# Last batch's tail reworked: feature sum seeded from the float32r split, output bias folded into x and the clamp, and Pool's accumulate of x for the batch before it moved

A Trainium2 kernel in raw Bass, reviewed for correctness before it was run.

## The reference

~~~python
import numpy as np
import jax
import jax.numpy as jnp
def _softmax(x, axis=-1):
    return jax.nn.softmax(x, axis=axis)
def _gelu(x):
    return jax.nn.gelu(x, approximate=True)
def _silu(x):
    return jax.nn.silu(x)
def _sigmoid(x):
    return jax.nn.sigmoid(x)
def _layernorm(x, axis=-1, eps=1e-05):
    m = jnp.mean(x, axis=axis, keepdims=True)
    v = jnp.var(x, axis=axis, keepdims=True)
    return (x - m) / jnp.sqrt(v + eps)
def _scatter_add(tgt, idx, src, axis=0):
    return tgt.at[idx].add(src)
def _segment_sum(src, seg, n):
    return jax.ops.segment_sum(src, seg, n)
kernel_name = 'mk_cond_seq_d1_seqx_r2_a43de0'
def setup_inputs(seed: int=0):
    np.random.seed(seed)
    _w = jnp.asarray
    def _rec_inputs():
        import jax
        import jax.numpy as jnp
        _rk = jax.random.key(seed)
        x = 1.648e-05 + 1 * jax.random.normal(jax.random.fold_in(_rk, 1), (16, 512, 512), jnp.float32)
        _lenS = 512 - jax.random.randint(jax.random.fold_in(_rk, 7), (16,), 0, max(1, 512 // 4) + 1, jnp.int32)
        _lenS2 = 512 - jax.random.randint(jax.random.fold_in(_rk, 8), (16,), 0, max(1, 512 // 4) + 1, jnp.int32)
        cond_1024 = 0.00191187 + 0.999416 * jax.random.normal(jax.random.fold_in(_rk, 11), (16, 512), jnp.float32)
        _validS = jnp.arange(512)[None, :] < _lenS[:, None]
        _validS2 = jnp.arange(512)[None, :] < _lenS2[:, None]
        _causal = jnp.tril(jnp.ones((512, 512), dtype=bool))
        mask_BxSxSx11_ik0 = jnp.where(jnp.ones((16, 512, 512, 11), dtype=bool), 0, 1).astype(jnp.int32)
        return (x, cond_1024, mask_BxSxSx11_ik0)
    x, cond_1024, mask_BxSxSx11_ik0 = _rec_inputs()
    def _L0_cond_setup():
        import jax, jax.numpy as jnp
        import numpy as np
        NONGT = 20
        H = 16
        NEG = -9000000000000000.0
        def _gat_attention(self_feat, cond_adj, label_bias, Wq, bq, Wk, bk, Wout, bout):
            B, N, F = self_feat.shape
            ng = min(NONGT, N)
            dh = F // H
            kv = self_feat[:, :ng]
            qh = (self_feat @ Wq.T + bq).reshape(B, N, H, dh)
            kh = (kv @ Wk.T + bk).reshape(B, ng, H, dh)
            aff = jnp.einsum('bnhd,bmhd->bnhm', qh, kh) * (1.0 / np.sqrt(dh))
            mask = cond_adj[:, :, None, :] > 0
            aff = jnp.where(mask, aff, NEG) + label_bias[:, :, None, :]
            w = jax.nn.softmax(aff, axis=-1)
            out_t = jnp.einsum('bnhm,bmf->bnhf', w, kv)
            out = jnp.einsum('bnhf,hgf->bnhg', out_t, Wout) + bout.reshape(H, F // H)
            return out.reshape(B, N, F)
        def _forward(v, q, adj, W_self, b_self, w_bias, b_bias, Wq, bq, Wk, bk, Wout, bout):
            adj_f = adj.astype(jnp.float32)
            exp_v = v
            row_zero = exp_v.sum(-1) == 0
            q_exp = jnp.where(row_zero[..., None], 0.0, q[:, None, :])
            vcq = jnp.concatenate([exp_v, q_exp], axis=-1)
            self_feat = vcq @ W_self.T + b_self
            output = self_feat
            for d in range(2):
                A = adj_f if d == 0 else jnp.swapaxes(adj_f, 1, 2)
                A = A[:, :, :NONGT, :]
                cond = A.sum(-1)
                vb = A @ w_bias + b_bias
                output = output + _gat_attention(self_feat, cond, vb, Wq[d], bq[d], Wk[d], bk[d], Wout[d], bout[d])
            rel = jax.nn.relu(output)
            return exp_v + rel
        key = jax.random.key(seed)
        ks = jax.random.split(key, 8)
        B, N, L, F, Q = (128, 36, 11, 512, 512)
        IN = F + Q
        s = 0.02
        return {'v': jax.random.normal(ks[0], (B, N, F), jnp.float32), 'q': jax.random.normal(ks[1], (B, Q), jnp.float32), 'adj': jax.random.randint(ks[2], (B, N, N, L), 0, 2, jnp.int32), 'W_self': jax.random.normal(ks[3], (F, IN), jnp.float32) * s, 'b_self': jnp.zeros((F,), jnp.float32), 'w_bias': jax.random.normal(ks[4], (L,), jnp.float32) * s, 'b_bias': jnp.zeros((), jnp.float32), 'Wq': jax.random.normal(ks[5], (2, F, F), jnp.float32) * s, 'bq': jnp.zeros((2, F), jnp.float32), 'Wk': jax.random.normal(ks[6], (2, F, F), jnp.float32) * s, 'bk': jnp.zeros((2, F), jnp.float32), 'Wout': jax.random.normal(ks[7], (2, H, F // H, F), jnp.float32) * s, 'bout': jnp.zeros((2, F), jnp.float32)}
    _L0_cond_all = _L0_cond_setup()
    _L0_cond_in = {k: v for k, v in _L0_cond_all.items() if k in ('W_self', 'b_self', 'w_bias', 'b_bias', 'Wq', 'bq', 'Wk', 'bk', 'Wout', 'bout')}
    del _L0_cond_all
    return {'x': x, 'cond_1024': cond_1024, 'mask_BxSxSx11_ik0': mask_BxSxSx11_ik0, 'L0_cond_W_self': _L0_cond_in['W_self'], 'L0_cond_b_self': _L0_cond_in['b_self'], 'L0_cond_w_bias': _L0_cond_in['w_bias'], 'L0_cond_b_bias': _L0_cond_in['b_bias'], 'L0_cond_Wq': _L0_cond_in['Wq'], 'L0_cond_bq': _L0_cond_in['bq'], 'L0_cond_Wk': _L0_cond_in['Wk'], 'L0_cond_bk': _L0_cond_in['bk'], 'L0_cond_Wout': _L0_cond_in['Wout'], 'L0_cond_bout': _L0_cond_in['bout']}
def reference(x, cond_1024, mask_BxSxSx11_ik0, L0_cond_W_self, L0_cond_b_self, L0_cond_w_bias, L0_cond_b_bias, L0_cond_Wq, L0_cond_bq, L0_cond_Wk, L0_cond_bk, L0_cond_Wout, L0_cond_bout):
    import jax
    import jax.numpy as jnp
    def _L0_cond_ref(v, q, adj, W_self, b_self, w_bias, b_bias, Wq, bq, Wk, bk, Wout, bout):
        import jax, jax.numpy as jnp
        import numpy as np
        NONGT = 20
        H = 16
        NEG = -9000000000000000.0
        def _gat_attention(self_feat, cond_adj, label_bias, Wq, bq, Wk, bk, Wout, bout):
            B, N, F = self_feat.shape
            ng = min(NONGT, N)
            dh = F // H
            kv = self_feat[:, :ng]
            qh = (self_feat @ Wq.T + bq).reshape(B, N, H, dh)
            kh = (kv @ Wk.T + bk).reshape(B, ng, H, dh)
            aff = jnp.einsum('bnhd,bmhd->bnhm', qh, kh) * (1.0 / np.sqrt(dh))
            mask = cond_adj[:, :, None, :] > 0
            aff = jnp.where(mask, aff, NEG) + label_bias[:, :, None, :]
            w = jax.nn.softmax(aff, axis=-1)
            out_t = jnp.einsum('bnhm,bmf->bnhf', w, kv)
            out = jnp.einsum('bnhf,hgf->bnhg', out_t, Wout) + bout.reshape(H, F // H)
            return out.reshape(B, N, F)
        def _forward(v, q, adj, W_self, b_self, w_bias, b_bias, Wq, bq, Wk, bk, Wout, bout):
            adj_f = adj.astype(jnp.float32)
            exp_v = v
            row_zero = exp_v.sum(-1) == 0
            q_exp = jnp.where(row_zero[..., None], 0.0, q[:, None, :])
            vcq = jnp.concatenate([exp_v, q_exp], axis=-1)
            self_feat = vcq @ W_self.T + b_self
            output = self_feat
            for d in range(2):
                A = adj_f if d == 0 else jnp.swapaxes(adj_f, 1, 2)
                A = A[:, :, :NONGT, :]
                cond = A.sum(-1)
                vb = A @ w_bias + b_bias
                output = output + _gat_attention(self_feat, cond, vb, Wq[d], bq[d], Wk[d], bk[d], Wout[d], bout[d])
            rel = jax.nn.relu(output)
            return exp_v + rel
        return _forward(v, q, adj, W_self, b_self, w_bias, b_bias, Wq, bq, Wk, bk, Wout, bout)
    x = _L0_cond_ref(x, cond_1024, mask_BxSxSx11_ik0, L0_cond_W_self, L0_cond_b_self, L0_cond_w_bias, L0_cond_b_bias, L0_cond_Wq, L0_cond_bq, L0_cond_Wk, L0_cond_bk, L0_cond_Wout, L0_cond_bout)
    return x
_drawn_inputs = setup_inputs
def setup_inputs(seed=0):
    import zlib
    import numpy as np
    out = dict(_drawn_inputs(seed))
    spreads = {'L0_cond_b_self': (0.0, 0.1),
     'L0_cond_bq': (0.0, 0.1),
     'L0_cond_bk': (0.0, 0.1),
     'L0_cond_bout': (0.0, 0.1)}
    factors = {}
    for name, (base, spread) in spreads.items():
        noise = np.random.default_rng([zlib.crc32(name.encode()), seed]).standard_normal(out[name].shape)
        drawn = base * np.exp(spread * noise) if base else spread * noise
        out[name] = jnp.asarray(drawn.astype(out[name].dtype))
    for name, factor in factors.items():
        out[name] = (out[name] * factor).astype(out[name].dtype)
    return out
~~~

## The kernel before

This version passed the check below.

Parts that the change does not touch are left out, as marked.

~~~python
from contextlib import ExitStack
import concourse.bass as bass
import numpy as np
from concourse import mybir
F32 = mybir.dt.float32
F32R = mybir.dt.float32r
I32 = mybir.dt.int32
ALU = mybir.AluOpType
ACT = mybir.ActivationFunctionType
AX_X = mybir.AxisListType.X
P = 128
F = 512
FC = F // P
N = 512
T = N // P
M = 20
L = 11
H = 16
DH = F // H
D = 2
H4 = P // DH
HG = H // H4
GD = HG * D
BLK = H4 * M
S = GD * BLK
SH = S // 2
QG = HG * H4
MA = 16
MR = M - MA
WC = HG + 1
XL = 2
FL = 1
G2 = HG // 2
GU = FC * G2
LG = 3
GB = 3
VD = 2 * H4 * D
NEG = -9000000000000000.0
SCALE = 1.0 / np.sqrt(DH)
def build(nc, B, a, out):
    KV = B * M
    VB_ROWS = (P // M) * M
    v_chunks = [(r, min(VB_ROWS, KV - r)) for r in range(0, KV, VB_ROWS)]
    with ExitStack() as ctx:
        def sb(name, shape, dt=F32, stack=ctx):
            return stack.enter_context(nc.sbuf_tensor(name, shape, dt))
        def sem(name):
            return ctx.enter_context(nc.semaphore(name))
        gen = ctx.enter_context(nc.psum_tensor("gen", [P, 2, 512], F32))
        aff = ctx.enter_context(nc.psum_tensor("aff", [P, 2, 2, 512], F32))
        tp = ctx.enter_context(nc.psum_tensor("tp", [P, 2, 512], F32))
        w1h, w1l = sb("w1h", [P, FC, F], F32R), sb("w1l", [P, FC, F], F32R)
        wq = sb("wq", [P, HG, D, F])
        ident = sb("ident", [P, P])
        wb = sb("wb", [P, L + 1])
        qb = sb("qb", [P, FC, B])
        bself = sb("bself", [P, FC])
        nz = sb("nz", [P, N])
        vrc, pmask = sb("vrc", [P, DH]), sb("pmask", [P, HG])
        bosum = sb("bosum", [P, HG])
        bqc, bqp = sb("bqc", [P, GD]), sb("bqp", [P, GD])
        x = sb("x", [P, FC, N])
        z1 = sb("z1", [P, T, S])
        xn = sb("xn", [P, 2, F])
        rsum, nzc = sb("rsum", [P, T]), sb("nzc", [P, T])
        bd = sb("bd", [P, GD, GB, 2, M])
        msk = sb("msk", [P, T, D, M, L], I32)
        prod = sb("prod", [P, T, D * M, L + 1])
        bx = sb("bx", [P, T, D, M])
        cond = sb("cond", [P, T, D * M])
        one = sb("one", [P, T])
        cb = sb("cb", [P, S])
        khc = sb("khc", [P, GB, GD, M])
# ... lines 74 to 76 left out
        def slots(*held):
            made = {}
            for k in range(max(len(h) for h in held)):
                with ExitStack() as own:
                    for n, h in enumerate(held):
# ... lines 82 to 114 left out
        xn0 = z1_flat.rearrange("p (t f) -> p t f", t=T)
        vsb = z1_flat.rearrange("p (s h d g e) -> p s h d g e", s=2, h=H4, d=D, g=HG)
        sfh, sfl = sb("sfh", [P, FC, N], F32R), sb("sfl", [P, FC, N], F32R)
        sff = [sb("sff0", [P, FC, N])]
        gh, gl = sb("gh", [P, GB, FC, S], F32R), sb("gl", [P, GB, FC, S], F32R)
        z = [sb("z0", [P, T, S]), z1]
        zr = sb("zr", [P, T, P])
        sff.append(sb("sff1", [P, FC, N]))
        sff.append(sb("sff2", [P, FC, N]))
        va = sb("va", [P, HG, DH])
        vr = sb("vr", [P, HG, DH])
        kh_dram = nc.dram_tensor("kh_scratch", (P, B * GD * M), F32, kind="Internal").ap()
        c_dram = nc.dram_tensor("c_scratch", (B, S), F32, kind="Internal").ap()
        v_dram = nc.dram_tensor("v_scratch", (H4 * D, B, M, HG * DH), F32, kind="Internal").ap()
        nz_dram = nc.dram_tensor("nz_scratch", (B, N), F32, kind="Internal").ap()
        s_small, s_late, s_q_in, s_w2, s_kvx = sem("small_in"), sem("small_late_in"), sem("q_in"), sem("w2_in"), sem("kvx_in")
        s_w1 = [sem("w1_in0"), sem("w1_in1"), sem("w1_in2"), sem("w1_in3")]
        s_wk = [sem("wk_in0"), sem("wk_in1"), sem("wk_in2"), sem("wk_in3")]
        s_wo, s_wq, s_id = sem("wo_in"), sem("wq_in"), sem("ident_in")
        s_zero, s_w1h, s_w1l, s_kvh, s_kvl = sem("zeroed"), sem("w1_high"), sem("w1_low"), sem("kvx_high"), sem("kvx_low")
        s_wkh, s_wkl, s_woh, s_wol = sem("wk_high"), sem("wk_low"), sem("wo_high"), sem("wo_low")
        s_onesr, s_one, s_q, s_qrow, s_qt, s_qb = (sem("ones_set"), sem("one_set"), sem("q_ready"), sem("q_rows"),
                                                    sem("q_transposed"), sem("qb_done"))
        s_kvs, s_kvq = sem("kv_sums"), sem("kv_query")
        s_sfk, s_sfkf, s_sfkh, s_sfkl = sem("kv_feat"), sem("kv_feat_full"), sem("kv_feat_high"), sem("kv_feat_low")
        s_kp, s_k, s_cp, s_c4 = sem("k_ready"), sem("k_done"), sem("bqk_ready"), sem("bqk_done")
        s_bqp, s_bqd, s_bh, s_bl = sem("bq_with_bself"), sem("bq_blocks"), sem("bqk_high"), sem("bqk_low")
        s_vp, s_vc, s_bo = sem("v_ready"), sem("v_copied"), sem("bout_sum")
        s_cst, s_vst = sem("bqk_stored"), [sem("v_stored0"), sem("v_stored1"), sem("v_stored2")]
        s_xin = sem("x_in")
        s_out = [sem("out_stored0"), sem("out_stored1"), sem("out_stored2")]
        s_kst = [sem("kh_stored0"), sem("kh_stored1")]
        s_mskin, s_khin, s_cin, s_vin = sem("mask_in"), sem("kh_in"), sem("bqk_in"), sem("v_in")
        s_xn0, s_xnin, s_rsum, s_nzc, s_nzst, s_nzin = (sem("rows0_in"), sem("rows_in"), sem("row_sums"), sem("nonzero_rows"), sem("nonzero_stored"),
                                                 sem("nonzero_in"))
        s_xh, s_xl, s_xl1 = sem("x_high_done"), sem("x_low_done"), sem("x_low_done1")
        s_sf, s_sfq, s_sfh, s_sfl, s_sfl2 = (sem("sf_ready"), sem("sf_query_added"), sem("sf_high_done"), sem("sf_low_done"),
                                              sem("sf_low_done2"))
        s_sfd = sem("sf_low_part")
# ... lines 154 to 158 left out
        s_tp, s_wt, s_wt3 = sem("transposed"), sem("wt_copied"), sem("last_wt_copied")
        s_vr, s_pv, s_u, s_relu, s_ya, s_y = (sem("v_rest_done"), sem("attn_ready"), sem("sum_sf_done"),
                                        sem("relu_done"), sem("x_added"), sem("out_done"))
        s_sub3, s_w3, s_bs, s_y3 = sem("last_shifted"), sem("last_weights_done"), sem("last_bosum_added"), sem("last_out_done")
# ... lines 163 to 171 left out
        SMALL = 3
        LATE = 5
        WARM = 11
        XP = 2
        KEYS = (3, 3, 3, 1)
# ... lines 177 to 181 left out
        def key_bank(g):
            return (gen if g % 4 < 2 else tp)[:, g % 2, 0:KV]
        def pv_bank(b, h):
            if b == B - 1:
                return aff[:, h // 2, h % 2, :]
# ... lines 187 to 191 left out
        LAST_ORDER = (1, 2, 0, 3, 4)
# ... lines 193 to 195 left out
        def last_tp(c):
            return chunk(B - 1, LAST_ORDER.index(c) + 1)
        def x_lows(n, c):
            if n == 0:
                return s_xl, c + 1
# ... lines 201 to 215 left out
        def _(sp):
# ... lines 217 to 245 left out
            sp.dma_start(kvx[:], a["kvx"]).then_inc(s_kvx, 16)
            sp.dma_start(ident[:], a["ident"]).then_inc(s_id, 16)
            for c in range(FC):
                sp.dma_start(w1raw[:, c], a["w1T"][:, c]).then_inc(s_w1[c], 16)
            for dst, src in ((bself, "bself"), (bkc, "bkc"), (bo, "bo")):
                sp.dma_start(dst[:], a[src]).then_inc(s_small, 16)
            for c in range(FC):
                sp.dma_start(wkT[:, c], a["wkT"][:, c]).then_inc(s_wk[c], 16)
            sp.dma_start(woT[:], a["woT"]).then_inc(s_wo, 16)
            load_x(0)
            sp.dma_start(xn0, a["xn"][0]).then_inc(s_xn0, 16)
            sp.dma_start(wq[:], a["wq"]).then_inc(s_wq, 16)
            sp.dma_start(bsrow[:], a["bself_row"].to_broadcast([P, F])).then_inc(s_late, 16)
            for dst, src in ((bqc, "bqc"), (bqd, "heads"), (wb, "wb"), (pmask, "pmask")):
# ... lines 260 to 291 left out
            store_values(2)
            sp.wait_ge(s_sfl, FL)
            load_nonzero(1)
            sp.wait_ge(s_neg, 6)
# ... lines 296 to 299 left out
            def store_out(b):
                sp.wait_ge(s_ya, b * 16 + 16)
                sp.dma_start(out[bass.ds(b, 1)].rearrange("o p c n -> p (o c n)"),
                             sff[b % 3][:].rearrange("p c n -> p (c n)")).then_inc(s_out[b % 3], 16)
            def batch(b, slot, i, ahead):
                if b in starts[:-1]:
                    sp.wait_ge(s_bd, group(b) + 1)
# ... lines 307 to 310 left out
                if ahead == 2:
                    for c in (FC - 2, FC - 1):
                        sp.wait_ge(*x_lows(b + 1, c))
                    if b == 0:
                        sp.wait_ge(*x_lows(1, XP - 1))
                    load_x(b + 2)
                    sp.wait_ge(s_rsum, b * 2 + 5)
# ... lines 318 to 323 left out
                if ahead == 2:
                    store_nonzero(b + 2)
                    load_rows(b + 3, 0)
                    sp.wait_ge(s_sfl, (b + 2) * FL)
                    load_nonzero(b + 2)
                if ahead >= 1:
                    sp.wait_ge(s_pv, b * HG + HG)
                    load_v(b + 1)
                else:
                    for j in (1, 2, 0, 3):
                        if j == 0:
                            sp.wait_ge(s_y, 1)
                        else:
                            sp.wait_ge(s_y3, j)
                        sp.dma_start(out[b, :, j], sff[b % 3][:, j, :]).then_inc(s_out[b % 3], 16)
                    for k in range(3):
                        stored = len(range(k, B, 3))
# ... lines 341 to 343 left out
        def _(pe):
# ... lines 345 to 357 left out
            def query_columns():
                pe.wait_ge(s_id, 16)
                pe.wait_ge(s_qrow, 1)
                for f in range(FC):
# ... lines 362 to 431 left out
            def self_feat(n, f, between=None):
# ... lines 433 to 437 left out
                for c in range(FC):
                    if f == 0:
                        pe.wait_ge(*x_lows(n, c))
                    mm = parts(gen[:, f % 2, :], (w1h[:, c, cols], w1l[:, c, cols]), (xh[:, c, :], xl[:, c, :]), c == 0, c == FC - 1)
                    if c == FC - 1:
                        mm.then_inc(s_sf, 1)
                    if between is not None and c == KEYS[f]:
                        for k in range(G2):
                            key_products(between, G2 * f + k)
            def key_products(pair, u, first=False):
                f, k = u // G2, u % G2
                if u == 0:
# ... lines 450 to 472 left out
            def scores(b, slot, pair, tiles):
                for t in tiles:
                    if b > 0 or t >= 2:
                        pe.wait_ge(s_z, b * T + (t - 1))
                    for f in range(FC):
# ... lines 478 to 481 left out
                        if t == 0 and f < FC - FL:
                            pe.wait_ge(s_sfl2, b * (FC - FL) + (f + 1))
                        elif t == 0:
                            pe.wait_ge(s_sfl, b * FL + FL)
                        sh, sl = sfh[:, f, t * P:(t + 1) * P], sfl[:, f, t * P:(t + 1) * P]
                        for i, (s, g) in enumerate(((sh, gh), (sh, gl), (sl, gh))):
# ... lines 488 to 504 left out
            def last_transposes(b, slot, t):
                for c in LAST_ORDER[:WC - 1]:
# ... lines 507 to 511 left out
                    elif c == 0:
                        pe.wait_ge(s_wr, b * T + T)
                        src = zr[:, t, :]
                    else:
                        pe.wait_ge(s_w3, 1 if c <= 2 else 2)
                        src = z[1 - slot][:, t, (c - 1) * P:c * P]
                    mm = nc.tensor.transpose(wt_bank(b, c)[:, t * P:(t + 1) * P], src, ident[:])
                    if t == T - 1:
                        mm.then_inc(s_tp, 1)
            def last_chunk(b, slot):
                pe.wait_ge(*last_wt(1))
                pe.wait_ge(s_w3, 2)
                for t in range(T):
                    src = z[slot if t < T - 1 else 1 - slot]
                    mm = nc.tensor.transpose(wt_bank(b, WC - 1)[:, t * P:(t + 1) * P], src[:, t, (WC - 2) * P:(WC - 1) * P], ident[:])
                mm.then_inc(s_tp, 1)
            def start_sum(b, slot, j):
                pe.wait_ge(s_z, b * T + (T - 1 if j < 2 else T + j - 2))
                pe.wait_ge(s_bs, j + 1)
                nc.tensor.matmul(pv_bank(b, j), ident[:], sff[b % 3][:, j, :], start=True, stop=False)
            def attend_rest(b, slot):
                pe.wait_ge(s_vr, b + 1)
                if b < B - 1:
                    pe.wait_ge(s_wt, chunk(b, WC))
                    pe.wait_ge(s_sfl, (b + 1) * FL + FL)
                else:
                    pe.wait_ge(*last_wt(0))
                for h in range(H4):
                    r = slice(h * DH, (h + 1) * DH)
                    nc.tensor.matmul(pv_bank(b, h), vr[r].rearrange("p j e -> p (j e)"), wt(b, 0)[r], start=(b < B - 1), stop=False)
            def attend(b, chunks):
                if b == B - 1:
                    for j in chunks:
                        pe.wait_ge(*last_wt(j + 1))
                for h in range(H4):
                    r = slice(h * DH, (h + 1) * DH)
                    for j in chunks:
                        mm = nc.tensor.matmul(pv_bank(b, h)[j * DH:(j + 1) * DH], va[r, j, :], wt(b, j + 1)[r], start=False, stop=True)
                    if chunks[-1] == HG - 1:
                        mm.then_inc(s_pv, 1)
# ... lines 552 to 575 left out
            values(2, 1)
            def batch(b, slot, i, ahead):
                n = b + 1
                pair = next_group(b)
# ... lines 580 to 611 left out
        def _(act):
            def x_high(n):
                act.wait_ge(s_xin, n * 16 + 16)
                for c in range(FC):
                    nc.scalar.activation(xh[:, c, :], x[:, c, :], ACT.Copy).then_inc(s_xh, 1)
            def row_sums(n, half, count):
                act.wait_ge(s_xnin, count)
# ... lines 619 to 622 left out
            def edge_terms(n):
                act.wait_ge(s_cond, n + 1)
                nc.scalar.activation(cond[:], cond[:], ACT.Relu).then_inc(s_neg, 1)
                act.wait_ge(s_neg, n * 3 + 1)
                nc.scalar.activation(cond[:], cond[:], ACT.Relu, scale=-1.0, bias=one[:, 0:1]).then_inc(s_neg, 1)
                act.wait_ge(s_neg, n * 3 + 2)
                nc.scalar.activation(prod[:, :, :, L], cond[:], ACT.Identity, scale=NEG, bias=wb[:, L:L + 1]).then_inc(s_neg, 1)
            def labels(n, some):
                for l in some:
                    last = nc.scalar.activation(prod[:, :, :, l], msk[:, :, :, :, l].rearrange("p t d m -> p t (d m)"), ACT.Copy, scale=wb[:, l:l + 1])
                last.then_inc(s_prod, 1)
            def sf_high(n, slot, f):
                act.wait_ge(s_sfq, n * FC + (f + 1))
                nc.scalar.activation(sfh[:, f, :], sff[n % 3][:, f, :], ACT.Copy).then_inc(s_sfh, 1)
            def k_blocks(pair):
                act.wait_ge(s_khin, pair * 16 + 16)
                for h in range(H4):
                    r = slice(h * DH, (h + 1) * DH)
                    last = nc.scalar.activation(bd[r, :, 0:sizes[pair], h % 2, :], khc[r, 0:sizes[pair]].rearrange("p b g m -> p g b m"), ACT.Copy)
                last.then_inc(s_bd, 1)
            def evict_g(pair, u):
                act.wait_ge(s_g, pair * GU + (u + 1))
                for r in range(2):
                    hi = nc.scalar.activation(g_part(gh, pair, u, r), g_bank(pair, u, r), ACT.Copy)
                hi.then_inc(s_gh, 1)
            def evict_wt(b, c):
                act.wait_ge(s_tp, last_tp(c) if b == B - 1 else chunk(b, c + 1))
                if b == B - 1 and c == LAST_ORDER[0]:
                    act.wait_ge(s_wr, b * T + T)
                nc.scalar.activation(wt(b, c), wt_bank(b, c).rearrange("p (t q) -> p t q", t=T), ACT.Copy).then_inc(s_wt, 1)
            def relu(b, slot, j):
                act.wait_ge(s_u, b * HG + (j + 1))
                nc.scalar.activation(sff[b % 3][:, j, :], sff[b % 3][:, j, :], ACT.Relu, bias=bosum[:, j:j + 1]).then_inc(s_relu, 1)
            def add_bosum(b, slot, j):
                if j == 0:
                    act.wait_ge(s_sfl2, (b + 1) * (FC - FL))
                    act.wait_ge(s_sfl, (b + 1) * FL)
                nc.scalar.activation(sff[b % 3][:, j, :], sff[b % 3][:, j, :], ACT.Identity, bias=bosum[:, j:j + 1]).then_inc(s_bs, 1)
            def last_relu(b, slot, j):
                act.wait_ge(s_pv, b * HG + (j + 1))
                nc.scalar.activation(sff[b % 3][:, j, :], pv_bank(b, j), ACT.Relu).then_inc(s_relu, 1)
            def copy_values(c, d):
                r, nr = v_chunks[c]
                act.wait_ge(s_vp, c * D + d + 1)
                if c == 0 and d == 0:
                    act.wait_ge(s_rsum, 2)
                if c >= 2 and d == 0:
                    act.wait_ge(s_vst[c - 2], 16)
                nc.scalar.activation(vsb[0:nr, c % 2, :, d], tp[0:nr, d, :].rearrange("p (g h e) -> p h g e", g=HG, h=H4), ACT.Copy).then_inc(s_vc, 1)
            act.wait_ge(s_kvx, 16)
            for c in range(FC):
                nc.scalar.activation(kvh[:, c], kvx[:, c], ACT.Copy).then_inc(s_kvh, 1)
            for c in range(FC):
                act.wait_ge(s_w1[c], 16)
                nc.scalar.activation(w1h[:, c], w1raw[:, c], ACT.Copy).then_inc(s_w1h, 1)
                if c == 0:
                    act.wait_ge(s_q, 1)
                    nc.scalar.activation(qrow[:], gen[0:B, 0, :], ACT.Copy).then_inc(s_qrow, 1)
            act.wait_ge(s_small, 16 * SMALL)
            def wk_high(c):
                act.wait_ge(s_wk[c], 16)
                nc.scalar.activation(wkh[:, c], wkT[:, c], ACT.Copy).then_inc(s_wkh, 1)
            def key_feat_high(c):
                act.wait_ge(s_sfkf, c + 1)
                nc.scalar.activation(sfkvh[:, c, :], sfkv[:, c].rearrange("p b m -> p (b m)"), ACT.Identity,
                                     bias=bself[:, c:c + 1]).then_inc(s_sfkh, 1)
            wk_high(0)
            wk_high(1)
# ... lines 691 to 695 left out
            key_feat_high(3)
            act.wait_ge(s_wo, 16)
            act.wait_ge(s_sfkl, FC)
            for c in range(2):
                nc.scalar.activation(woh[:, c], woT[:, c], ACT.Copy).then_inc(s_woh, 1)
            x_high(0)
            for c in range(2, FC):
                nc.scalar.activation(woh[:, c], woT[:, c], ACT.Copy).then_inc(s_woh, 1)
            def bias_high(g):
                if g == 0:
# ... lines 706 to 708 left out
                nc.scalar.activation(bh[:, g, :].rearrange("p (b m) -> p b m", m=M), kh[:, :, g, :], ACT.Copy,
                                     scale=bqp[:, g:g + 1]).then_inc(s_bh, 1)
            copy_values(0, 0)
            act.wait_ge(s_late, 16 * LATE)
            nc.scalar.activation(bqr[:], bqd[:], ACT.Copy).then_inc(s_bqd, 1)
            for g in range(FC):
                bias_high(g)
# ... lines 716 to 725 left out
            act.wait_ge(s_cp, 1)
            nc.scalar.activation(c4[:].rearrange("h b m -> h (b m)"), aff[0:D * QG, 0, 0, 0:KV], ACT.Copy).then_inc(s_c4, 1)
            act.wait_ge(s_bo, 2)
            sf_high(0, 0, 0)
# ... lines 730 to 754 left out
                act.wait_ge(s_sub, b * T + (t + 1))
                nc.scalar.activation(z[slot][:, t, :], z[slot][:, t, :], ACT.Exp).then_inc(s_exp, 1)
            def next_labels(n, k):
                if k == 0:
                    act.wait_ge(s_mskin, n * 16 + 16)
                    act.wait_ge(s_vred, n * D)
                labels(n, range(k, L, LG))
            def batch(b, slot, i, ahead):
                n, other = b + 1, 1 - slot
                next_g, pair = next_group(b) is not None, next_group(b)
                if b == 0:
                    exponential(0, 0, 0)
                    edge_terms(1)
                if next_g:
                    k_blocks(pair)
                elif ahead >= 1 and b > 0:
                    next_labels(n, 0)
                if ahead == 0:
                    for j in range(HG):
                        add_bosum(b, slot, j)
                exponential(b, slot, 1)
                if ahead >= 1 and b > 0:
                    next_labels(n, 0 if next_g else 1)
                exponential(b, slot, 2)
                if ahead == 2:
                    row_sums(b + 2, 0, b * 32 + 48)
                if ahead >= 1 and b > 0:
                    next_labels(n, 1 if next_g else 2)
                if ahead == 0:
                    act.wait_ge(s_sub3, 1)
                    nc.scalar.activation(z[slot][:, T - 1, :], z[slot][:, T - 1, :], ACT.Exp).then_inc(s_exp, 1)
                    for c in LAST_ORDER[::2]:
                        evict_wt(b, c)
                    last_relu(b, slot, 0)
                    return
                exponential(b, slot, 3)
                if next_g:
                    evict_g(pair, 0)
# ... lines 793 to 827 left out
        def _(dve):
            def row_sums(n, half, src, s_in, count):
                dve.wait_ge(s_in, count)
                nc.vector.tensor_reduce(rsum[:, 2 * half:2 * half + 2], src, AX_X, ALU.add).then_inc(s_rsum, 1)
            def nonzero(n, stored):
                dve.wait_ge(s_rsum, n * 2 + 2)
# ... lines 834 to 836 left out
            def add_query(n, slot, f):
# ... lines 838 to 842 left out
                nc.vector.scalar_tensor_tensor(sff[n % 3][:, f, :], nz[:], qb[:, f, bass.ds(n, 1)], gen[:, f % 2, :],
                                               ALU.mult, ALU.add).then_inc(s_sfq, 1)
            def sf_low(n, slot):
                f = FC - 1
                dve.wait_ge(s_sfh, n * FC + FC)
                nc.vector.tensor_tensor(gen[:, f % 2, :], gen[:, f % 2, :], sfh[:, f, :].bitcast(F32), ALU.subtract).then_inc(s_sfd, 1)
                dve.wait_ge(s_sfd, n + 1)
                nc.vector.scalar_tensor_tensor(sfl[:, f, :], nz[:], qb[:, f, bass.ds(n, 1)], gen[:, f % 2, :], ALU.mult, ALU.add).then_inc(s_sfl, 1)
            def g_low(pair, u):
                dve.wait_ge(s_gh, pair * GU + (u + 1))
                for r in range(2):
                    lo = nc.vector.tensor_tensor(g_part(gl, pair, u, r), g_bank(pair, u, r), g_part(gh, pair, u, r).bitcast(F32), ALU.subtract)
                lo.then_inc(s_gl, 1)
            def last_evict_wt(c):
                dve.wait_ge(s_tp, last_tp(c))
                if c == LAST_ORDER[1]:
                    dve.wait_ge(s_wr, B * T)
                nc.vector.tensor_copy(wt(B - 1, c), wt_bank(B - 1, c).rearrange("p (t q) -> p t q", t=T)).then_inc(s_wt3, 1)
            def last_sub_max(b, slot, t):
                dve.wait_ge(s_mx, b * T + T + 1)
                zt = z[slot][:, t, :].rearrange("p (g m) -> p g m", m=M)
                nc.vector.tensor_tensor(zt, zt, mx[:, t, :].unsqueeze(2).to_broadcast([P, D * QG, M]), ALU.subtract).then_inc(s_sub3, 1)
            def last_normalise(b, slot, t):
                dve.wait_ge(s_rcp, b * T + (t + 1))
                for g in (slice(0, QG), slice(QG, D * QG)):
                    nc.vector.tensor_tensor(z[1 - slot][:, t, 0:HG * P].rearrange("p (g m) -> p g m", m=MA)[:, g],
                                            z[slot][:, t, :].rearrange("p (g m) -> p g m", m=M)[:, g, 0:MA],
                                            rcp[:, t, g].unsqueeze(2).to_broadcast([P, QG, MA]), ALU.mult).then_inc(s_w3, 1)
            def last_out(b, slot, j):
                dve.wait_ge(s_pv, b * HG + (j + 1))
                nc.vector.scalar_tensor_tensor(sff[b % 3][:, j, :], pv_bank(b, j), 0.0, x[:, j, :], ALU.max, ALU.add).then_inc(s_y3, 1)
            def add_sf(b, slot, j):
                dve.wait_ge(s_pv, b * HG + (j + 1))
                nc.vector.tensor_tensor(sff[b % 3][:, j, :], pv_bank(b, j), sff[b % 3][:, j, :], ALU.add).then_inc(s_u, 1)
            def label_sum(n, d):
                if d == 0:
                    dve.wait_ge(s_prod, n * LG + LG)
                    dve.wait_ge(s_neg, n * 3 + 3)
                nc.vector.tensor_reduce(bx[:, :, d, :], prod[:, :, d * M:(d + 1) * M], AX_X, ALU.add).then_inc(s_vred, 1)
            def label_mask(n):
                dve.wait_ge(s_mskin, n * 16 + 16)
                nc.vector.tensor_reduce(cond[:].rearrange("p t (d m) -> p t d m", d=D), msk[:], AX_X, ALU.add).then_inc(s_cond, 1)
            def shift(b, slot, t):
                dve.wait_ge(s_aff, b * T + (t + 1))
                dve.wait_ge(s_bx, b * T + (t + 1))
                zt = z[slot][:, t, :].rearrange("p (s e) -> p s e", s=2)
                nc.vector.tensor_tensor(zt, aff[:, t % 2, :, 0:SH], zt, ALU.add).then_inc(s_z, 1)
                dve.wait_ge(s_z, b * T + (t + 1))
                nc.vector.tensor_reduce(mx[:, t, :], z[slot][:, t, :].rearrange("p (g m) -> p g m", m=M), AX_X, ALU.max).then_inc(s_mx, 1)
            def last_shift(b, slot, half):
                t, heads = T - 1, slice(half * D * QG // 2, (half + 1) * D * QG // 2)
                dve.wait_ge(s_aff, b * T + T + half)
                dve.wait_ge(s_bx, b * T + T)
                zt = z[slot][:, t, half * SH:(half + 1) * SH]
                nc.vector.tensor_tensor(zt, aff[:, t % 2, half, 0:SH], zt, ALU.add).then_inc(s_z, 1)
                dve.wait_ge(s_z, b * T + T + half)
                nc.vector.tensor_reduce(mx[:, t, heads], zt.rearrange("p (g m) -> p g m", m=M), AX_X, ALU.max).then_inc(s_mx, 1)
            def total(b, slot, t):
                dve.wait_ge(s_exp, b * T + (t + 1))
                nc.vector.tensor_reduce(rcp[:, t, :], z[slot][:, t, :].rearrange("p (g m) -> p g m", m=M), AX_X, ALU.add).then_inc(s_sum, 1)
                dve.wait_ge(s_sum, b * T + (t + 1))
                nc.vector.reciprocal(rcp[:, t, :], rcp[:, t, :]).then_inc(s_rcp, 1)
            def key(g):
                dve.wait_ge(s_kp, g + 1)
                nc.vector.tensor_scalar(kh[:, :, g, :], key_bank(g).rearrange("p (b m) -> p b m", m=M), bkc[:, g:g + 1], float(SCALE),
                                        ALU.add, ALU.mult).then_inc(s_k, 1)
            def query_bias(g):
                if g >= 3:
                    dve.wait_ge(s_bqp, g - 2)
                nc.vector.tensor_tensor_reduce(prod[:].rearrange("p t m l -> p (t m l)")[:, (g % 3) * F:(g % 3 + 1) * F],
                                               wq[:, g // D, g % D, :], bsrow[:], 1.0, bqc[:, g:g + 1],
                                               ALU.mult, ALU.add, bqp[:, g:g + 1]).then_inc(s_bqp, 1)
            nc.vector.memset(ones_r[:].bitcast(F32), 1.0).then_inc(s_onesr, 1)
            nc.vector.memset(one[:], 1.0).then_inc(s_one, 1)
# ... lines 917 to 931 left out
            dve.wait_ge(s_small, 16 * SMALL)
            nc.vector.tensor_tensor(bosum[:], bo[:, 0], bo[:, 1], ALU.add).then_inc(s_bo, 1)
            dve.wait_ge(s_kvq, FC)
            def key_feat(f):
                whole = sfkv[:, f].rearrange("p b m -> p (b m)")
                dve.wait_ge(s_sfk, f + 1)
                nc.vector.tensor_tensor(whole, whole, aff[:, f // 2, f % 2, 0:KV], ALU.add).then_inc(s_sfkf, 1)
            def wk_low(c):
                dve.wait_ge(s_wkh, c + 1)
                nc.vector.tensor_tensor(wkl[:, c], wkT[:, c], wkh[:, c].bitcast(F32), ALU.subtract).then_inc(s_wkl, 1)
            def key_feat_low(f):
                dve.wait_ge(s_sfkh, f + 1)
                nc.vector.scalar_tensor_tensor(sfkvl[:, f, :], sfkv[:, f].rearrange("p b m -> p (b m)"), bself[:, f:f + 1], sfkvh[:, f, :].bitcast(F32),
                                               ALU.add, ALU.subtract).then_inc(s_sfkl, 1)
            def wo_low(c):
                dve.wait_ge(s_woh, c + 1)
# ... lines 948 to 966 left out
            dve.wait_ge(s_bo, 1)
            nc.vector.tensor_tensor(bosum[:], bosum[:], bself[:], ALU.add).then_inc(s_bo, 1)
            dve.wait_ge(s_wq, 16)
            dve.wait_ge(s_late, 16 * LATE)
            for g in range(FC):
# ... lines 972 to 1011 left out
            def first_batch(b, slot):
# ... lines 1013 to 1033 left out
                for j in range(HG):
                    add_sf(b, slot, j)
            def batch(b, slot, i, ahead):
                if b == 0:
                    return first_batch(b, slot)
# ... lines 1039 to 1089 left out
        def _(pool):
# ... lines 1091 to 1093 left out
            def sf_low(n, slot, f):
                pool.wait_ge(s_sfh, n * FC + (f + 1))
                nc.gpsimd.tensor_tensor(sfl[:, f, :], sff[n % 3][:, f, :], sfh[:, f, :].bitcast(F32), ALU.subtract).then_inc(s_sfl2, 1)
            def bias(n, slot, t):
                nc.gpsimd.tensor_tensor(
                    z[slot][:, t, :].rearrange("p (q e) -> p q e", q=QG), cb[:].rearrange("p (q e) -> p q e", q=QG),
                    bx[:, t].rearrange("p d m -> p (d m)").unsqueeze(1).to_broadcast([P, QG, D * M]), ALU.add).then_inc(s_bx, 1)
            def heads(v, t, m):
                return v[:, t, :].unsqueeze(2).to_broadcast([P, D * QG, m])
# ... lines 1103 to 1121 left out
            def value_rest(b):
                pool.wait_ge(s_vin, b * (16 * VD) + 16 * VD)
                nc.gpsimd.tensor_tensor(vr[:], vrc[:].unsqueeze(1).to_broadcast([P, HG, DH]),
                                        pmask[:].unsqueeze(2).to_broadcast([P, HG, DH]), ALU.mult).then_inc(s_vr, 1)
            def add_x(b):
                pool.wait_ge(s_relu, b * HG + HG)
                nc.gpsimd.dma_start(sff[b % 3][:].rearrange("p c n -> p (c n)"), a["x"][bass.ds(b, 1)].rearrange("o p c n -> p (o c n)"),
                                    accum_op=ALU.add).then_inc(s_ya, 16)
            pool.wait_ge(s_wkl, FC)
            for c in range(FC):
# ... lines 1132 to 1137 left out
            pool.wait_ge(s_vp, D * len(v_chunks))
            bias(0, 0, 0)
            bias(0, 0, 1)
            bias(0, 0, 2)
            def batch(b, slot, i, ahead):
                n, other = b + 1, 1 - slot
                if b == 0:
                    sub_max(0, 0, 0)
                    bias(0, 0, 3)
                    x_low(1, 0)
                    sub_max(0, 0, 1)
                    normalise_rest(0, 0, 0)
                    x_low(1, 1)
                    normalise(b, slot, 0)
                else:
                    if ahead >= 1:
                        x_low(n, 0)
                        x_low(n, 1)
                    pool.wait_ge(s_pv, b * HG)
                    normalise_rest(b, slot, 0)
                    normalise(b, slot, 0)
                    sub_max(b, slot, 1)
                    if ahead >= 1:
                        x_low(n, 2)
                sub_max(b, slot, 2)
                normalise_rest(b, slot, 1)
                normalise(b, slot, 1)
                if ahead >= 1:
                    sub_max(b, slot, 3)
                normalise_rest(b, slot, 2)
                normalise(b, slot, 2)
                normalise_rest(b, slot, 3)
                if ahead >= 1:
                    normalise(b, slot, 3)
                value_rest(b)
                if b > 0:
                    add_x(b - 1)
                if ahead >= 1:
                    for f in range(FC - FL):
                        sf_low(n, other, f)
                    pool.wait_ge(s_vred, n * D + D)
                    pool.wait_ge(s_cin, n * 16 + 16)
                    for t in range(T):
                        bias(n, other, t)
                        if t == 0 and ahead == 2:
                            nonzero(b + 2)
                    sub_max(n, other, 0)
                else:
                    pool.wait_ge(s_relu, b * HG + 1)
                    nc.gpsimd.tensor_tensor(sff[b % 3][:, 0, :], sff[b % 3][:, 0, :], x[:, 0, :], ALU.add).then_inc(s_y, 1)
            batches(batch)
def kernel(x, cond_1024, mask_BxSxSx11_ik0, L0_cond_W_self, L0_cond_b_self, L0_cond_w_bias, L0_cond_b_bias,
           L0_cond_Wq, L0_cond_bq, L0_cond_Wk, L0_cond_bk, L0_cond_Wout, L0_cond_bout):
    import concourse.bacc as bacc
    from concourse.bass_utils import run_bass_kernel_spmd
    f32 = np.float32
    B = x.shape[0]
# ... lines 1195 to 1227 left out
    ins["pmask"] = np.tile(np.eye(HG, dtype=f32), (H4 * D * MR, 1))
    nc = bacc.Bacc("TRN2", target_bir_lowering=False, num_devices=1, dynamic_dma_scratch_size=8192)
    aps = {}
    for name, v in ins.items():
        aps[name] = nc.dram_tensor(f"in_{name}", v.shape, mybir.dt.from_np(v.dtype), kind="ExternalInput").ap()
    out = nc.dram_tensor("out_y", (B, P, FC, N), F32, kind="ExternalOutput").ap()
# ... lines 1234 to 1238 left out
~~~

## The change

The last batch should no longer need a ScalarE pass that adds the bias sum to `sff` before TensorE can seed the output banks. TensorE now seeds each bank with two float32r identity products, one of `sfh` and one of `sfl`. The bias enters at the end through max(p, -bosum) + (x + bosum), which equals relu(p + bosum) + x. Pool also issues the x accumulate of the previous batch earlier in the last batch, so that its store finishes sooner.

~~~diff
--- before.py
+++ after.py
@@ -51,8 +51,9 @@
         tp = ctx.enter_context(nc.psum_tensor("tp", [P, 2, 512], F32))
         w1h, w1l = sb("w1h", [P, FC, F], F32R), sb("w1l", [P, FC, F], F32R)
         wq = sb("wq", [P, HG, D, F])
         ident = sb("ident", [P, P])
+        identr, nbo = sb("identr", [P, P], F32R), sb("nbo", [P, HG])
         wb = sb("wb", [P, L + 1])
         qb = sb("qb", [P, FC, B])
         bself = sb("bself", [P, FC])
         nz = sb("nz", [P, N])
@@ -129,9 +130,9 @@
         nz_dram = nc.dram_tensor("nz_scratch", (B, N), F32, kind="Internal").ap()
         s_small, s_late, s_q_in, s_w2, s_kvx = sem("small_in"), sem("small_late_in"), sem("q_in"), sem("w2_in"), sem("kvx_in")
         s_w1 = [sem("w1_in0"), sem("w1_in1"), sem("w1_in2"), sem("w1_in3")]
         s_wk = [sem("wk_in0"), sem("wk_in1"), sem("wk_in2"), sem("wk_in3")]
-        s_wo, s_wq, s_id = sem("wo_in"), sem("wq_in"), sem("ident_in")
+        s_wo, s_wq, s_id, s_idr = sem("wo_in"), sem("wq_in"), sem("ident_in"), sem("ident_rounded")
         s_zero, s_w1h, s_w1l, s_kvh, s_kvl = sem("zeroed"), sem("w1_high"), sem("w1_low"), sem("kvx_high"), sem("kvx_low")
         s_wkh, s_wkl, s_woh, s_wol = sem("wk_high"), sem("wk_low"), sem("wo_high"), sem("wo_low")
         s_onesr, s_one, s_q, s_qrow, s_qt, s_qb = (sem("ones_set"), sem("one_set"), sem("q_ready"), sem("q_rows"),
                                                     sem("q_transposed"), sem("qb_done"))
@@ -526,10 +527,11 @@
                     mm = nc.tensor.transpose(wt_bank(b, WC - 1)[:, t * P:(t + 1) * P], src[:, t, (WC - 2) * P:(WC - 1) * P], ident[:])
                 mm.then_inc(s_tp, 1)
             def start_sum(b, slot, j):
                 pe.wait_ge(s_z, b * T + (T - 1 if j < 2 else T + j - 2))
-                pe.wait_ge(s_bs, j + 1)
-                nc.tensor.matmul(pv_bank(b, j), ident[:], sff[b % 3][:, j, :], start=True, stop=False)
+                pe.wait_ge(s_idr, 1)
+                nc.tensor.matmul(pv_bank(b, j), identr[:], sfh[:, j, :], start=True, stop=False)
+                nc.tensor.matmul(pv_bank(b, j), identr[:], sfl[:, j, :], start=False, stop=False)
             def attend_rest(b, slot):
                 pe.wait_ge(s_vr, b + 1)
                 if b < B - 1:
                     pe.wait_ge(s_wt, chunk(b, WC))
@@ -652,16 +654,18 @@
                 nc.scalar.activation(wt(b, c), wt_bank(b, c).rearrange("p (t q) -> p t q", t=T), ACT.Copy).then_inc(s_wt, 1)
             def relu(b, slot, j):
                 act.wait_ge(s_u, b * HG + (j + 1))
                 nc.scalar.activation(sff[b % 3][:, j, :], sff[b % 3][:, j, :], ACT.Relu, bias=bosum[:, j:j + 1]).then_inc(s_relu, 1)
-            def add_bosum(b, slot, j):
-                if j == 0:
-                    act.wait_ge(s_sfl2, (b + 1) * (FC - FL))
-                    act.wait_ge(s_sfl, (b + 1) * FL)
-                nc.scalar.activation(sff[b % 3][:, j, :], sff[b % 3][:, j, :], ACT.Identity, bias=bosum[:, j:j + 1]).then_inc(s_bs, 1)
+            def x_plus_bosum(b):
+                for c in (FC - 2, FC - 1):
+                    act.wait_ge(*x_lows(b, c))
+                nc.scalar.activation(identr[:], ident[:], ACT.Copy).then_inc(s_idr, 1)
+                nc.scalar.activation(nbo[:], bosum[:], ACT.Copy, scale=-1.0).then_inc(s_bs, 1)
+                for j in range(1, HG):
+                    nc.scalar.activation(x[:, j, :], x[:, j, :], ACT.Identity, bias=bosum[:, j:j + 1]).then_inc(s_bs, 1)
             def last_relu(b, slot, j):
                 act.wait_ge(s_pv, b * HG + (j + 1))
-                nc.scalar.activation(sff[b % 3][:, j, :], pv_bank(b, j), ACT.Relu).then_inc(s_relu, 1)
+                nc.scalar.activation(sff[b % 3][:, j, :], pv_bank(b, j), ACT.Relu, bias=bosum[:, j:j + 1]).then_inc(s_relu, 1)
             def copy_values(c, d):
                 r, nr = v_chunks[c]
                 act.wait_ge(s_vp, c * D + d + 1)
                 if c == 0 and d == 0:
@@ -769,10 +773,9 @@
                     k_blocks(pair)
                 elif ahead >= 1 and b > 0:
                     next_labels(n, 0)
                 if ahead == 0:
-                    for j in range(HG):
-                        add_bosum(b, slot, j)
+                    x_plus_bosum(b)
                 exponential(b, slot, 1)
                 if ahead >= 1 and b > 0:
                     next_labels(n, 0 if next_g else 1)
                 exponential(b, slot, 2)
@@ -869,9 +872,10 @@
                                             z[slot][:, t, :].rearrange("p (g m) -> p g m", m=M)[:, g, 0:MA],
                                             rcp[:, t, g].unsqueeze(2).to_broadcast([P, QG, MA]), ALU.mult).then_inc(s_w3, 1)
             def last_out(b, slot, j):
                 dve.wait_ge(s_pv, b * HG + (j + 1))
-                nc.vector.scalar_tensor_tensor(sff[b % 3][:, j, :], pv_bank(b, j), 0.0, x[:, j, :], ALU.max, ALU.add).then_inc(s_y3, 1)
+                dve.wait_ge(s_bs, j + 1)
+                nc.vector.scalar_tensor_tensor(sff[b % 3][:, j, :], pv_bank(b, j), nbo[:, j:j + 1], x[:, j, :], ALU.max, ALU.add).then_inc(s_y3, 1)
             def add_sf(b, slot, j):
                 dve.wait_ge(s_pv, b * HG + (j + 1))
                 nc.vector.tensor_tensor(sff[b % 3][:, j, :], pv_bank(b, j), sff[b % 3][:, j, :], ALU.add).then_inc(s_u, 1)
             def label_sum(n, d):
@@ -1156,8 +1160,10 @@
                     pool.wait_ge(s_pv, b * HG)
                     normalise_rest(b, slot, 0)
                     normalise(b, slot, 0)
                     sub_max(b, slot, 1)
+                    if ahead == 0:
+                        add_x(b - 1)
                     if ahead >= 1:
                         x_low(n, 2)
                 sub_max(b, slot, 2)
                 normalise_rest(b, slot, 1)
@@ -1169,9 +1175,9 @@
                 normalise_rest(b, slot, 3)
                 if ahead >= 1:
                     normalise(b, slot, 3)
                 value_rest(b)
-                if b > 0:
+                if b > 0 and ahead >= 1:
                     add_x(b - 1)
                 if ahead >= 1:
                     for f in range(FC - FL):
                         sf_low(n, other, f)
~~~

## The check

The check is the build for the chip, then a run in the instruction-level simulator with its race detector on. The run must end, and the outputs must be finite and agree with the reference within bounds. The ways it can end:

A. it passes
B. a data race: two accesses to the same memory (SBUF, PSUM or DRAM) that nothing orders, a PSUM bank conflict among them
C. a semaphore race: a wait that different increments can meet, or an increment or clear that is not ordered with a wait and can change what the wait sees
D. deadlock or hang: instructions wait on each other for ever, whether the build finds the cycle, the simulator stops, or the run times out
E. NaN or inf turns up in an output or on the way
F. wrong values: finite, but they differ from the reference by more than the check allows
G. a read of memory that was never written or still holds another tile's data, or an access out of bounds
H. the build refuses the kernel: no space, an operand or instruction that the hardware rules do not allow, or a check of the builder such as low-precision accumulation
I. the chip stops the program with an error

## The review, before the run

Only the last batch changes: b = 15, `ahead == 0`, `sff[0]`.

**Algebra.** Columns 1 to 3 compute max(p, -bosum) + x + bosum, which is relu(p + bosum) + x. Column 0 uses `last_relu` with `bias=bosum`, then Pool adds `x[:, 0, :]`. `x_plus_bosum` skips that column (`range(1, HG)`), so the bias enters once everywhere.

**Seed numerics.** `sfl` is the remainder of `sff` after `sfh`, so two identity products restore nearly all of fp32. The first uses `start=True` and the second `start=False`. `attend_rest` uses `start=(b < B - 1)`, which is False here, so nothing clears the seed.

**PE reads of sfh and sfl.** The dropped `s_bs` wait covered the old seed's read of `sff`, not these. `scores` at t == 0 already waits on `s_sfl2` for f < 3 and on `s_sfl` for f = 3, on the same engine and earlier. No batch 16 rewrites either tensor.

**PSUM.** The bank reuse wait in `start_sum` (`s_z` at 63, 63, 64, 65) is unchanged. It still follows the DVE reads of `aff`.

**identr and nbo.** `s_idr` rises once and PE waits for 1. ACT does not wait on `s_id` in this code, but PE did long before, and ACT has since waited on PE results. `bosum` is covered by `act.wait_ge(s_bo, 2)`.

**s_bs.** `nbo` makes it 1 and columns 1, 2, 3 make it 2, 3, 4. `last_out` waits for `j + 1`, so both its scalar and its x column are ready.

**x overwritten in place.** `x_lows(b, 2)` and `x_lows(b, 3)` are the pair SP uses before reloading x. Pool runs columns 0 and 1 before 2, and each x_low follows its x_high.

**sff overwritten.** `last_relu` and `last_out` wait on `s_pv`. PE reached it after `s_sfl2`, so Pool's reads of `sff` are finished.

**Deadlock.** The moved `add_x(14)` waits for `s_relu` 60. ACT's batch 15 has no relu of batch 14 before its return, so those four belong to batch 14. They need `add_sf(14)` and `s_pv`, and Pool has already waited for `s_pv` 60. No cycle appears.

**Space.** `identr` and `nbo` cost 528 bytes per partition. SBUF is nearly full, with the DMA scratch cut to 8192, so a refusal is possible but not indicated.

**Least trusted: `s_ya` and the moved `add_x(b - 1)`.** All the accumulate DMAs share one semaphore. SP's `store_out(13)` waits for 13·16 + 16 = 224. For that to mean `add_x(13)`, `add_x(14)` must not start before SP has passed the wait.

The Trainium skill's DMA page says that a later DMA's early engine completions can fill an earlier DMA's count, and that one queue gives no completion order. The kernel agrees elsewhere: `s_out`, `s_vst` and `s_w1` are split into several semaphores.

In the old order, `add_x(14)` came after `value_rest(15)`. That function waits on `s_vin`, raised by `load_v(15)`, which SP issues at the end of its batch 14. `store_out(13)` must lie earlier in that SP batch, in one of the elided stretches. The chain was: wait 224, `load_v(15)`, `s_vin`, Pool, `add_x(14)`.

The new order issues `add_x(14)` after `sub_max(15, slot, 1)` and before `value_rest(15)`. Pool's waits between the two accumulates are `s_sfh`, `s_vred`, `s_cin`, `s_pv`, the softmax semaphores and `s_relu`. `s_out[1]` from `store_out(13)` has no batch 16 to wait on it.

Only `s_cin` could carry the order, if SP loaded c for batch 15 after `store_out(13)`. That would stall Pool's bias work behind the accumulate, so an earlier load is more likely. With it earlier, increments of `add_x(14)` are unordered with SP's wait for 224. The store of batch 13 could then read `sff[1]` before its x has fully landed.

Chances: A 32, B 6, C 50, D 2, E 1, F 2, G 1, H 5, I 1.

Forecast: C

## The result

The version failed with a semaphore race.

~~~text
SemaphoreRace: Pool (I-8301) increments semaphore 198:x_added from 224 to 240 and is not ordered after SP (I-617)'s wait for it >= 224, which can be met by Pool (I-8278) (incremented it to 224) and also by this update: on hardware the wait may pass after either.
~~~

## The repair

A later version passed the same check. Against the failing version:

~~~diff
--- before.py
+++ after.py
@@ -1156,18 +1156,19 @@
                 else:
                     if ahead >= 1:
                         x_low(n, 0)
                         x_low(n, 1)
                     pool.wait_ge(s_pv, b * HG)
                     normalise_rest(b, slot, 0)
                     normalise(b, slot, 0)
                     sub_max(b, slot, 1)
                     if ahead == 0:
+                        pool.wait_ge(s_ya, (b - 1) * 16)
                         add_x(b - 1)
                     if ahead >= 1:
                         x_low(n, 2)
                 sub_max(b, slot, 2)
                 normalise_rest(b, slot, 1)
                 normalise(b, slot, 1)
                 if ahead >= 1:
                     sub_max(b, slot, 3)
                 normalise_rest(b, slot, 2)
~~~

## Why

**The fault.** All of Pool's accumulates raise one semaphore. `add_x` ends in `.then_inc(s_ya, 16)`, and `store_out` waits with `sp.wait_ge(s_ya, b * 16 + 16)`. There are 16 batches, and the count runs as follows.

- `add_x(13)` takes `s_ya` from 208 to 224.
- `store_out(13)` waits for 13·16 + 16 = 224.
- `add_x(14)` takes it from 224 to 240.

So the values in the message identify the parties: the update to 224 is `add_x(13)`, the update to 240 is `add_x(14)`, and the wait is the one in `store_out(13)`. SP's wait means "x has been added to batch 13" only if no increment of `add_x(14)` can help to reach 224.

**What the change took away.** Before it, `add_x(14)` stood after `value_rest(15)` in Pool's code. `value_rest` begins with `pool.wait_ge(s_vin, b * (16 * VD) + 16 * VD)`. At b = 15 that count is completed by `load_v(15)`, which SP issues from `load_v(b + 1)` in its batch 14. If `store_out(13)` stands before that load in SP's code, its wait for 224 had passed before Pool could start `add_x(14)`.

The calls of `store_out` are in lines left out, so this chain is an inference. It agrees with the earlier version having passed.

The change adds `if ahead == 0:` with `add_x(b - 1)` directly after `sub_max(b, slot, 1)`, ahead of `value_rest(b)`. The `s_vin` wait now comes after the DMA and no longer protects it.

Of Pool's waits in between that can be read, none is on `s_ya` or on a store. The wait inside `add_x(14)`, `s_relu` at 60, speaks of batch 14's relu on `sff[2]`, while `store_out(13)` reads `sff[1]`. The message shows that nothing else, `s_cin` included, supplied the order. The same move left batches 1 to 14 alone, since they keep `add_x(b - 1)` after `value_rest(b)`.

**The repair.** Its one line is `pool.wait_ge(s_ya, (b - 1) * 16)`, which is 14·16 = 224 at b = 15. Pool issues `add_x(14)` only after `s_ya` has reached 224. With `add_x(14)` not yet issued, only `add_x(13)` and its predecessors can have brought it there.

This is a cure and not just a silencing. SP's wait for 224 can now be completed by `add_x(13)` alone, and the full count means that its data has landed. The line does not make `add_x(14)` wait for SP: SP may pass its wait later, when the count already stands at 240, and its meaning is unchanged.

The line cannot hang Pool, because `add_x(13)` comes earlier in Pool's own code, after `value_rest(14)` in batch 14. The later version passed the check.

**What has nothing to do with it.** The float32r seed, `x_plus_bosum`, `nbo` and the new `s_bs` waits are untouched by the repair, and the repaired version passed with them.

**Not settled.** The text does not show where SP calls `store_out(13)`. Splitting `s_ya` into several semaphores, as `s_out` is split, may be another way to remove the ambiguity; not run.

## On a chip

It could do harm: the Trainium skill's DMA page says that each of the 16 engines posts its own +1, and that a wait can pass early when a second DMA in flight on the same semaphore fills the count. `store_out(13)` could then store part of `sff[1]` before x was added there, giving wrong values in that batch with no error. That rests on the skill page and the code; no run on a chip is shown, and the harm needs `add_x(13)` still to be in flight when `add_x(14)` begins to complete.

## The review in hindsight

The review was right in letter and in place. The deciding step was to ask what had ordered the moved DMA before the move. It traced "wait 224, `load_v(15)`, `s_vin`, Pool, `add_x(14)`", saw that the new position precedes `value_rest(15)`, and listed Pool's remaining waits, finding only `s_cin` as a possible substitute. The message names the same semaphore and the same wait for 224, and as the unordered update the one to 240, which is that of `add_x(14)`.

One statement was too strong: "For that to mean `add_x(13)`, `add_x(14)` must not start before SP has passed the wait." It is enough that `add_x(14)` does not start before `add_x(13)` has delivered its full 16. The repair does exactly that and does not order Pool after SP.

The doubt about `s_cin` was fair, since the load of c is in lines left out.

## What to carry to other kernels

When a DMA is moved earlier, list every wait that the old position stood behind, including waits inside neighbouring helpers that serve another purpose. If successive DMAs share one counting semaphore and a wait is for an intermediate total, check that each later DMA cannot start until the earlier count is complete; otherwise its increments can meet a wait meant for the earlier one. A wait for the previous total on the issuing engine, just before the later DMA, was enough here, where the two accumulates write different `sff` buffers, and did not need the consumer to have gone first. A later DMA that writes the buffer the consumer reads must still be ordered after the consumer.
